# A change to a kernel

A Trainium2 kernel in raw Bass for eight cores. Each change is traced through the code before it is run; then its result is given, and at the end why.

## The inputs

From the reference program:

~~~python
kernel_name = 'mk_seq_postln_d1_jaxref_1024_6d8f92'
def setup_inputs(seed: int = 0):
    np.random.seed(seed)
    _w = jnp.asarray
    def _L0_attn_setup():
        import jax, jax.numpy as jnp
        import numpy as np
        import math
        B, S, DM, H = (4, 4096, 1024, 16)
        HD = DM // H
        key = jax.random.key(seed)
        ks = jax.random.split(key, 5)
        def xavier(k, shape):
            bound = math.sqrt(6.0 / (shape[0] + shape[1]))
            return jax.random.uniform(k, shape, jnp.float32, -bound, bound)
        return {'x': jax.random.normal(ks[0], (B, S, DM), jnp.float32), 'Wq': xavier(ks[1], (DM, DM)), 'Wk': xavier(ks[2], (DM, DM)), 'Wv': xavier(ks[3], (DM, DM)), 'Wfc': xavier(ks[4], (DM, DM))}
    _L0_attn_in = _L0_attn_setup()
    def _L0_ffn_setup():
        import jax, jax.numpy as jnp
        import numpy as np
        B, S, DIM = (4, 4096, 1024)
        BASE_COUPLING = 0.1
        NUM_CYCLES = 3
        def _gelu(x):
            return jax.nn.gelu(x, approximate=False)
        def _coupling_net(h, w1, b1, w2, b2, w3, b3, w4, b4):
            h = _gelu(h @ w1 + b1)
            h = _gelu(h @ w2 + b2)
            h = _gelu(h @ w3 + b3)
            return jax.nn.sigmoid(h @ w4 + b4)
        def _global_net(h, w1, b1, w2, b2, w3, b3):
            h = _gelu(h @ w1 + b1)
            h = _gelu(h @ w2 + b2)
            return jax.nn.sigmoid(h @ w3 + b3)
        def _twist(x):
            o_r, o_i, p_r, p_i = jnp.split(x, 4, axis=-1)
            return jnp.concatenate([p_r, -p_i, -o_r, o_i], axis=-1)
        key = jax.random.key(seed)
        ks = jax.random.split(key, 9)
        d = DIM
        def w(k, fan_in, fan_out):
            return jax.random.normal(k, (fan_in, fan_out), dtype=jnp.float32) / np.sqrt(fan_in).astype(np.float32)
        inp = {'x': jax.random.normal(ks[0], (B, S, d), dtype=jnp.float32)}
        cn_dims = [(d, d), (d, d // 2), (d // 2, d // 4), (d // 4, 1)]
        for i, (a, b) in enumerate(cn_dims):
            inp[f'cn_w{i + 1}'] = w(ks[1 + i], a, b)
            inp[f'cn_b{i + 1}'] = jnp.zeros((b,), dtype=jnp.float32)
        gc_dims = [(d, d // 2), (d // 2, d // 4), (d // 4, 1)]
        for i, (a, b) in enumerate(gc_dims):
            inp[f'gc_w{i + 1}'] = w(ks[5 + i], a, b)
            inp[f'gc_b{i + 1}'] = jnp.zeros((b,), dtype=jnp.float32)
        inp['adaptive_range'] = jnp.full((1,), 0.2, dtype=jnp.float32)
        return inp
    _L0_ffn_in = _L0_ffn_setup()
    _d = {
        "L0_attn_x": _L0_attn_in["x"],
        "L0_attn_Wq": _L0_attn_in["Wq"],
        "L0_attn_Wk": _L0_attn_in["Wk"],
        "L0_attn_Wv": _L0_attn_in["Wv"],
        "L0_attn_Wfc": _L0_attn_in["Wfc"],
        "L0_ffn_cn_w1": _L0_ffn_in["cn_w1"],
        "L0_ffn_cn_b1": _L0_ffn_in["cn_b1"],
        "L0_ffn_cn_w2": _L0_ffn_in["cn_w2"],
        "L0_ffn_cn_b2": _L0_ffn_in["cn_b2"],
        "L0_ffn_cn_w3": _L0_ffn_in["cn_w3"],
        "L0_ffn_cn_b3": _L0_ffn_in["cn_b3"],
        "L0_ffn_cn_w4": _L0_ffn_in["cn_w4"],
        "L0_ffn_cn_b4": _L0_ffn_in["cn_b4"],
        "L0_ffn_gc_w1": _L0_ffn_in["gc_w1"],
        "L0_ffn_gc_b1": _L0_ffn_in["gc_b1"],
        "L0_ffn_gc_w2": _L0_ffn_in["gc_w2"],
        "L0_ffn_gc_b2": _L0_ffn_in["gc_b2"],
        "L0_ffn_gc_w3": _L0_ffn_in["gc_w3"],
        "L0_ffn_gc_b3": _L0_ffn_in["gc_b3"],
        "L0_ffn_adaptive_range": _L0_ffn_in["adaptive_range"],
    }
    _x0 = _d["L0_attn_x"]
    _d["L0_attn_x"] = jax.random.normal(jax.random.fold_in(jax.random.key(seed), 1), (16, 2048, 1024), dtype=_x0.dtype)
    del _x0
    return _d
~~~

## The kernel

This version passes the check below. Parts that the changes do not touch are left out, as marked.

~~~python
import numpy as np
from contextlib import ExitStack
import concourse.bass as bass
import concourse.mybir as mybir
from concourse.bass_utils import run_bass_kernel_spmd
F32 = mybir.dt.float32
BF16 = mybir.dt.bfloat16
AF = mybir.ActivationFunctionType
ALU = mybir.AluOpType
AX = mybir.AxisListType
NCORES = 8
NTOK = 4096
D = 1024
NB = 8
NU = 128
NT = 32
LN_EPS = 1e-5
NEG = -1.0e30
# ... lines 19 to 26 stand in the diff
IDX = {}
def add_dense(kind, a, c, slot=None):
    IDX[(kind, a, c)] = len(DENSE)
    if slot is not None:
        SLOT_D[slot].append(len(DENSE))
    DENSE.append((kind, a, c))
def plan():
    f = 0
    for t in range(NSLOT):
        p, r = t % 16, t // 16
        if t >= LAG_FC and (t - LAG_FC) % 4 == 0 and (t - LAG_FC) // 4 < NT:
            j = (t - LAG_FC) // 4
# ... lines 39 to 46 stand in the diff
                    add_dense("QK"[ch // 8], r, ch % 8, t)
                elif r + 1 < NB:
                    add_dense("V", r + 1, ch % 8, t)
                else:
                    add_dense("Y", 0, ch % 8, t)
        elif r == NB and p in QKV_ORD and f < 8:
            add_dense("Z", 0, f, t)
            f += 1
    for n in range(1, NB):
        for f in range(16):
            add_dense("YZ"[f // 8], n, f % 8)
plan()
N_ATT_DENSE = IDX[("Y", 1, 0)]
EVN, ADDN, BANK, PREV = [], [], [], []
_last = {}
for _i, (_k, _a, _c) in enumerate(DENSE):
    EVN.append((EVN[-1] if EVN else 0) + (0 if _k == "FC" else 1))
    ADDN.append((ADDN[-1] if ADDN else 0) + (1 if _k == "FC" else 0))
# ... lines 65 to 68 left out
def build_nc():
    nc = bass.Bass("TRN2", target_bir_lowering=False)
    es = ExitStack()
    def din(name, shape):
        return nc.dram_tensor(name, shape, F32, kind="ExternalInput")
    dxT = din("xT", [NB, 128, 4096])
    dxr = din("xr", [NTOK, D])
    dwq, dwk, dwv, dwfc = (din(n, [128, 8192]) for n in ("wq", "wk", "wv", "wfc"))
# ... lines 77 to 87 left out
    dout = nc.dram_tensor("out", [NTOK, D], F32, kind="ExternalOutput")
    sD_ = nc.dram_tensor("s_scr", [NT, 128, D], F32, kind="Internal")
    x1D = nc.dram_tensor("x1_scr", [NT, 128, D], BF16, kind="Internal")
    gD = nc.dram_tensor("g_scr", [NB, 1536], F32, kind="Internal")
    vD = nc.dram_tensor("v_scr", [2, 512, D], BF16, kind="Internal")
    BASE = (nc.sbuf_base + 63) // 64 * 64
    def at(name, cols, dtype, o):
        t = nc.alloc_sbuf_tensor_at(name, [128, cols], dtype, offset=BASE + o)
        assert BASE + o + cols * mybir.dt.size(dtype) <= nc.sbuf_top, name
        return t
    wq = at("wq", 8192, BF16, 0)
    wk = at("wk", 8192, BF16, 16384)
    wv = at("wv", 8192, BF16, 32768)
    wfc = at("wfc", 8192, BF16, 49152)
    xT = [at("xT%d" % i, 4096, BF16, 65536 + 8192 * i) for i in range(2)]
    Qs = at("Qs", 4096, BF16, 81920)
    Ks = at("Ks", 4096, BF16, 90112)
# ... lines 105 to 111 stand in the diff
    ident = at("ident_sb", 128, BF16, 179456)
    nm = at("nm", 12, F32, 179712)
    ls = at("ls", 12, F32, 179776)
    rl = at("rl", 12, F32, 179840)
    xr = [at("xr%d" % i, 1024, F32, 180480 + 4096 * i) for i in range(2)]
# ... lines 117 to 123 stand in the diff
    w1 = at("w1", 8192, BF16, 147712)
    w1n = at("w1n", 4096, BF16, 0)
    w2 = at("w2", 4096, BF16, 8192)
    w3 = at("w3", 1024, BF16, 16384)
    w4 = at("w4", 256, BF16, 18432)
    gw1 = at("gw1", 4096, BF16, 18944)
    gw2 = at("gw2", 1024, BF16, 27136)
    gw3 = at("gw3", 256, BF16, 29184)
    gcol = [at("gcol%d" % i, 12, F32, 29696 + 64 * i) for i in range(2)]
    coef = [at("coef%d" % i, 20, F32, 29824 + 128 * i) for i in range(2)]
    ctmp = at("ctmp", 128, F32, 30080)
# ... lines 135 to 141 left out
    tmv = [at("tmv%d" % i, 512, F32, o) for i, o in enumerate((207104, 30720))]
    A1 = [at("A1%d" % i, 512, F32, o) for i, o in enumerate(
        (18944, 20992, 23040, 25088, 27136, 61440, 63488, 205056))]
    G = [at("G%d" % i, 1536, F32, 49152 + 6144 * i) for i in range(2)]
# ... lines 146 to 156 left out
    st = col("st", NT * 12, F32)
    ag = col("ag", NT * 2, F32)
    rs = col("rs", NT, F32)
    vt = col("vt", 4, F32)
    red = col("red", NT * 8, F32)
    mhalf = col("mhalf", 4, F32)
# ... lines 163 to 170 left out
    S = [bank("S0"), bank("S1")]
    TB = bank("T")
    AVB = bank("AV")
    XB = bank("X")
    DB = [bank("D0"), bank("D1"), bank("D2")]
    L2B = [S[0], S[1], TB, AVB]
# ... lines 177 to 181 left out
    def sems(name, k):
        return [sem(name + str(i)) for i in range(k)]
    sDN, sS, sT, sAV, sX, sL2, sL3, sL4, sGP, sCL = (
        sem(n) for n in ("sDN", "sS", "sT", "sAV", "sX", "sL2", "sL3", "sL4", "sGP", "sCL"))
    sEXP, sEV, sPT, sAVe, sXe, sHA, sHB, sH2, sH3, sTH, sFA, sGA = (
        sem(n) for n in ("sEXP", "sEV", "sPT", "sAVe", "sXe", "sHA", "sHB", "sH2", "sH3",
                         "sTH", "sFA", "sGA"))
    sNM, sRC, sNORM, sAVo, sADD, sBN, sAG, sXB, sRED, sG, sM, sV, sA, sFN, sCO, sWN, sGC, sMB, sB = (
        sem(n) for n in ("sNM", "sRC", "sNORM", "sAVo", "sADD", "sBN", "sAG", "sXB", "sRED",
                         "sG", "sM", "sV", "sA", "sFN", "sCO", "sWN", "sGC", "sMB", "sB"))
# ... lines 192 to 198 stand in the diff
    dMK, dID, dPK, dW1, dW2, dG, dGs = (sem(n) for n in ("dMK", "dID", "dPK", "dW1", "dW2", "dG", "dGs"))
    B1C, B2C, B3C, GB1, GB2 = 0, 8, 12, 15, 19
    def tensor_program(te):
        def scores(u):
            b, uu = divmod(u, 16)
            if u == 0:
                te.wait_ge(dMK, 32)
            if uu % 8 == 0:
                te.wait_ge(dQK[uu // 8], (96, 64)[uu // 8] * (b + 1))
            if u >= 2:
                te.wait_ge(sEXP, u - 1)
            for g in range(4):
                o = uu * 512 + g
                mm = te.matmul(S[u % 2][:, g * 128:(g + 1) * 128],
                               bass.AP(QX, o, [[8192, 72], [4, 128]]),
                               bass.AP(KX, uu * 512 + g * 8, [[8192, 72], [32, 16], [1, 8]]),
# ... lines 215 to 226 left out
        def weighted_sum(u):
# ... lines 228 to 230 left out
            if uu == 0:
                te.wait_ge(dVl[b % 2], 256 * (b // 2 + 1))
            te.wait_ge(sPT, u + 1)
            if u >= 1:
                te.wait_ge(sAVe, u)
                te.wait_ge(sAVo, u)
            for g in range(4):
                mm = te.matmul(AVB[:, g * 128:(g + 1) * 128],
# ... lines 239 to 241 left out
            mm.then_inc(sAV, 1)
# ... lines 243 to 250 left out
        def dense(i):
            kind, a, c = DENSE[i]
# ... lines 253 to 256 left out
            if c == 0:
                if kind == "V" and a > 0:
                    te.wait_ge(dXT[a % 2], 16 * ((a + 1) // 2))
                if kind == "FC":
                    if a == 0:
                        te.wait_ge(dWF, 16)
                    te.wait_ge(sAVe, 4 * a + 4)
                    te.wait_ge(sAVo, 4 * a + 4)
                if kind == "Y":
                    te.wait_ge(dX1L[a % 2], 64 * (a // 2 + 1))
                    if a == 0:
                        te.wait_ge(dW1, 16)
# ... lines 269 to 284 stand in the diff
                        l = w1n[:, k * 1024 + c * 128: k * 1024 + c * 128 + 128]
                    else:
                        w = {"Q": wq, "K": wk, "Y": w1, "Z": w1}[kind]
                        kk = k - 4 if kind == "Z" else k
                        l = w[:, kk * 1024 + c * 128: kk * 1024 + c * 128 + 128]
                    r = xT[a % 2][:, k * 512:(k + 1) * 512]
                mm = te.matmul(out, l, r, start=(k == 0), stop=(k == 7))
            mm.then_inc(sDN, 1)
        def layer2(q, ks):
            n, c = divmod(q, 3)
            if ks[0] == 0:
                if q == 0:
                    te.wait_ge(sEXP, NU)
                    te.wait_ge(sPT, NU)
                    te.wait_ge(sAVe, NU)
                    te.wait_ge(sAVo, NU)
# ... lines 301 to 316 left out
        def layer3(q):
            if q == 0:
                te.wait_ge(sXe, NT)
                te.wait_ge(sEV, EVN[N_ATT_DENSE - 1])
                te.wait_ge(sADD, 2 * NT)
# ... lines 322 to 335 left out
        def columns(c):
            if c == 0:
                te.wait_ge(sEV, EVN[IDX[("Z", NB - 1, 7)]])
# ... lines 339 to 366 left out
        for t in range(NSLOT):
            u, ut = t - LAG_S, t - LAG_T
            d = SLOT_D[t]
            if 0 <= u < NU:
                scores(u)
            if 0 <= ut < NU:
                transposes(ut)
            if t in XSLOT:
                x1_transposes(XSLOT[t])
            for i in d[:1]:
                dense(i)
            if 0 <= ut < NU:
# ... lines 379 to 385 stand in the diff
            q = 3 * n
            f = [IDX[("YZ"[i // 8], n + 1, i % 8)] for i in range(16)] if n + 1 < NB else []
            if n > 0:
                for i in f[0:1]:
                    dense(i)
                layer3(q)
                for i in f[1:2]:
                    dense(i)
                layer4(q)
# ... lines 395 to 442 left out
    def scalar_program(a):
# ... lines 444 to 446 left out
                a.wait_ge(sNORM, u - 1)
            for g in range(4):
                j = (u % 3) * 4 + g
                ins = a.activation(Pe[u % 2][:, g * 128:(g + 1) * 128], S[u % 2][:, g * 128:(g + 1) * 128],
                                   AF.Exp, bias=nm[:, j:j + 1], scale=1.0, accum_out=ls[:, j:j + 1])
            ins.then_inc(sEXP, 1)
        def evict(i):
            kind, b, c = DENSE[i]
            src = DB[BANK[i]][:, :]
# ... lines 456 to 464 stand in the diff
                    a.wait_ge(dQK[1], 64 * b)
                a.activation(bass.AP(Qs, c * 32, [[4096, 128], [256, 16], [1, 32]]),
                             src.rearrange("p (u t) -> p u t", u=16), AF.Copy, scale=0.125).then_inc(sEV, 1)
            elif kind == "K":
                a.activation(bass.AP(Ks, c * 32, [[4096, 128], [256, 16], [8, 4], [1, 8]]),
                             src.rearrange("p (u i g) -> p u g i", u=16, g=4), AF.Copy).then_inc(sEV, 1)
            else:
                if b == 0 and kind == "Y" and c == 0:
                    a.wait_ge(sDN, IDX[("V", NB - 1, 7)] + 1)
                if b == 0 and kind == "Z":
                    a.wait_ge(dQK[1], 64 * NB)
                if b == 1:
                    a.wait_ge(sS, NU)
                if b >= 2:
                    a.wait_ge(sA, 16 * (b - 1))
                dst = (yY if kind == "Y" else zZ)[b % 2]
                a.activation(dst[:, c * 512:(c + 1) * 512], src, AF.Copy).then_inc(sEV, 1)
        def evict_pt(u):
            a.wait_ge(sT, u + 1)
            if u >= 2:
                a.wait_ge(sAV, u - 1)
            a.activation(PT[u % 2][:, :], TBh[:, 0:512], AF.Copy).then_inc(sPT, 1)
# ... lines 487 to 498 stand in the diff
            if j >= 2:
                a.wait_ge(sRED, j - 1)
                a.wait_ge(dX1[j % 2], 16 * (j // 2))
            a.activation(x1T[j % 2][:, :], XBh[:, :], AF.Copy).then_inc(sXe, 1)
        def gelu_first(n, k):
            q = 3 * n
            a.wait_ge(sEV, EVN[IDX[("Y", n, k)]])
            if q >= 2:
                a.wait_ge(sL2, q - 1)
            else:
                a.wait_ge(sAV, NU)
            a.activation(h1[q % 2][:, k * 512:(k + 1) * 512], yY[n % 2][:, k * 512:(k + 1) * 512],
                         AF.Gelu, bias=pk[:, B1C + k:B1C + k + 1]).then_inc(sHA, 1)
        def gelu_next(q, k):
# ... lines 513 to 517 left out
            src = A1[k] if c == 1 else tmp[k % 4]
            a.activation(h1[q % 2][:, k * 512:(k + 1) * 512], src[:, :], AF.Gelu, bias=pk[:, B1C + k:B1C + k + 1]).then_inc(sHB, 1)
# ... lines 520 to 542 left out
        def tanh_columns(c0, c1):
            a.wait_ge(sCL, c1)
            a.activation(thc[:, c0 * 4:c1 * 4], bass.AP(DB[0], c0 * 8, [[512, 128], [2, (c1 - c0) * 4]]),
                         AF.Tanh, bias=cc[:, 0:1], scale=0.5).then_inc(sTC, 1)
        def final_a_last(i):
            cf = coef[(NB - 1) % 2]
            if i == 0:
                a.wait_ge(sCF, NB)
# ... lines 551 to 556 left out
        def final_a(j):
            n, i = divmod(j, 4)
            cf = coef[n % 2]
            a.wait_ge(sCF, n + 1)
# ... lines 561 to 567 left out
        def gelu_global(out, src, w, colbase):
            for m in range(w):
                ins = a.activation(out[:, m * 2:m * 2 + 2], src[:, m * 2:m * 2 + 2], AF.Gelu,
                                   bias=pk[:, colbase + m:colbase + m + 1])
            ins.then_inc(sGA, 1)
        for t in range(NSLOT):
            u, ut = t - LAG_S, t - LAG_T
            d = SLOT_D[t] if (SLOT_D[t] and DENSE[SLOT_D[t][0]][0] != "FC") else []
            if 0 <= ut < NU:
                evict_pt(ut)
            if 0 <= u < NU:
                exps(u)
            if t in XSLOT and t < NSLOT - 4:
# ... lines 581 to 595 stand in the diff
        for n in range(NB):
            q = 3 * n
            f = [IDX[("YZ"[i // 8], n + 1, i % 8)] for i in range(16)] if n + 1 < NB else []
            prev = [4 * (n - 1) + i for i in range(3)] if n > 0 else []
            more = n + 1 < NB
            if n > 0:
                for i in f[0:1]:
                    evict(i)
# ... lines 604 to 700 left out
    def vector_program(v):
# ... lines 702 to 707 left out
                            AX.X, ALU.max, negate=True).then_inc(sNM, 1)
        def normalise(u):
            j = (u % 3) * 4
            v.wait_ge(sEXP, u + 1)
            v.reciprocal(rl[:, j:j + 4], ls[:, j:j + 4]).then_inc(sRC, 1)
            v.wait_ge(sRC, u + 1)
            if u >= 3:
                v.wait_ge(sT, u - 2)
# ... lines 716 to 721 stand in the diff
            if h == 0:
                v.wait_ge(dXR[j % 2], 16 * (j // 2 + 1))
                if j == 0:
                    v.wait_ge(dVq, 64)
                if j >= 2:
                    v.wait_ge(dSst[j % 2], 16 * (j // 2))
            v.tensor_tensor(sT_[j % 2][:, h * 512:(h + 1) * 512], DB[BANK[i]][:, :],
                            xr[j % 2][:, h * 512:(h + 1) * 512], ALU.add).then_inc(sADD, 1)
        def statistics(j):
            for h in range(2):
                v.wait_ge(sADD, 2 * j + 1 + h)
                v.bn_stats(st[:, j * 12 + h * 6: j * 12 + h * 6 + 6],
                           sT_[j % 2][:, h * 512:(h + 1) * 512]).then_inc(sBN, 1)
            v.wait_ge(sBN, 2 * j + 2)
            v.bn_aggr(ag[:, j * 2:j * 2 + 2], st[:, j * 12:j * 12 + 12]).then_inc(sAG, 1)
        def x1_bf(j):
# ... lines 738 to 740 left out
            v.tensor_scalar(x1b[j % 2][:, :], sT_[j % 2][:, :], ag[:, j * 2:j * 2 + 1], rs[:, j:j + 1],
                            ALU.subtract, ALU.mult).then_inc(sXB, 1)
        def token_sum(j):
            v.wait_ge(sXe, j + 1)
            v.tensor_reduce(red[:, j * 8:j * 8 + 8], x1T[j % 2][:, :].rearrange("p (k t) -> p k t", k=8),
                            AX.X, ALU.add).then_inc(sRED, 1)
        def coupling(q):
# ... lines 748 to 751 left out
            v.tensor_scalar(G[n % 2][:, c * 512:(c + 1) * 512], th[:, :], cc[:, 3:4],
                            cc[:, 4 + n // 4:5 + n // 4], ALU.mult, ALU.add).then_inc(sG, 1)
        def cycle_two(n):
            g1 = G[n % 2][:, 0:512]
            y, z = yY[n % 2], zZ[n % 2]
            v.wait_ge(sG, 3 * n + 1)
            v.wait_ge(sEV, EVN[IDX[("Z", n, 7)]])
            if n >= 1:
                v.wait_ge(sHB, 16 * n)
            for k in range(9):
                if k < 8:
                    if k >= 4:
                        v.wait_ge(sA, 16 * n + k - 3)
                    v.tensor_tensor(tmp[k % 4][:, :], z[:, k * 512:(k + 1) * 512], g1, ALU.mult).then_inc(sM, 1)
                if k >= 1:
                    v.wait_ge(sM, 16 * n + k)
                    v.tensor_tensor(A1[k - 1][:, :], tmp[(k - 1) % 4][:, :],
                                    y[:, (k - 1) * 512:k * 512], ALU.add).then_inc(sA, 1)
        def second_product(n, ks):
            g1 = G[n % 2][:, 0:512]
            y, z = yY[n % 2], zZ[n % 2]
            for k in list(ks) + [ks[-1] + 1]:
                if k in ks:
                    if 8 * n + k >= 2:
                        v.wait_ge(sB, 8 * n + k - 1)
                    v.tensor_tensor(tmv[k % 2][:, :], y[:, k * 512:(k + 1) * 512], g1, ALU.mult).then_inc(sMB, 1)
                if k - 1 in ks:
                    v.wait_ge(sMB, 8 * n + k)
                    v.wait_ge(sM, 16 * n + 8)
                    v.tensor_tensor(z[:, (k - 1) * 512:k * 512], z[:, (k - 1) * 512:k * 512],
                                    tmv[(k - 1) % 2][:, :], ALU.subtract).then_inc(sB, 1)
        def cycle_three(n):
            g2 = G[n % 2][:, 512:1024]
# ... lines 785 to 787 left out
            for k in range(9):
                if k < 8:
# ... lines 790 to 794 left out
                    v.tensor_tensor(tmp[k % 4][:, :], z[:, k * 512:(k + 1) * 512], g2, ALU.mult).then_inc(sM, 1)
                if k >= 1:
                    v.wait_ge(sM, u0 + k)
                    v.tensor_tensor(tmp[(k - 1) % 4][:, :], tmp[(k - 1) % 4][:, :],
                                    A1[k - 1][:, :], ALU.add).then_inc(sA, 1)
        def final_v(j):
            n, i = divmod(j, 4)
            cf = coef[n % 2]
            v.wait_ge(sFA, j + 1)
            o, s = oT[j % 3], sL[j % 3]
            v.scalar_tensor_tensor(o[:, 0:512], s[:, 512:1024], cf[:, 4 + i:5 + i], o[:, 0:512],
                                   ALU.mult, ALU.add)
            v.scalar_tensor_tensor(o[:, 512:1024], s[:, 0:512], cf[:, 8 + i:9 + i], o[:, 512:1024],
                                   ALU.mult, ALU.add).then_inc(sFN, 1)
        for i in range(14):
            v.wait_ge(dF[i % 4], 16 * (i // 4 + 1))
# ... lines 811 to 817 stand in the diff
        v.tensor_scalar(cc[:, 0:1], pk[:, 14:15], 0.5, None, ALU.mult)
# ... lines 819 to 841 stand in the diff
                v.wait_ge(sDN, IDX[("Q", NB - 1, 7)] + 1)
                v.tensor_scalar(w1n[:, :], w1[:, 4096:8192], -1.0, None, ALU.mult).then_inc(sWN, 1)
        def coupling_columns(c0, c1):
            v.wait_ge(sTC, 1 + c0 // 2)
            if c0 == 0:
                v.wait_ge(sCF, NB - 2)
            v.tensor_scalar(gcol[(NB - 1) % 2][:, c0 * 4:c1 * 4], thc[:, c0 * 4:c1 * 4], cc[:, 3:4],
                            cc[:, 4 + (NB - 1) // 4:5 + (NB - 1) // 4], ALU.mult, ALU.add).then_inc(sGZ, 1)
        def final_v_last(i):
# ... lines 851 to 853 left out
            v.scalar_tensor_tensor(o[:, 0:512], s[:, 512:1024], cf[:, 4 + i:5 + i], o[:, 0:512],
                                   ALU.mult, ALU.add)
            v.scalar_tensor_tensor(o[:, 512:1024], s[:, 0:512], cf[:, 8 + i:9 + i], o[:, 512:1024],
                                   ALU.mult, ALU.add).then_inc(sFN, 1)
        v.wait_ge(sRED, NT)
        v.tensor_reduce(gsum[:, :], bass.AP(red, 0, [[NT * 8, 128], [128, 2], [1, 8], [8, 16]]),
                        AX.X, ALU.add).then_inc(sRED, 1)
        v.wait_ge(sRED, NT + 1)
        v.tensor_scalar(bass.AP(gc, 0, [[16, 128], [1, 2], [2, 8]]),
                        bass.AP(gsum, 0, [[16, 128], [8, 2], [1, 8]]),
# ... lines 864 to 866 left out
        v.tensor_scalar(cc[:, 4:6], gth[:, :], cc[:, 2:3], 0.1, ALU.mult, ALU.add).then_inc(sCO, 1)
# ... lines 868 to 885 left out
        final_v(4 * (NB - 2) + 1)
        coupling_columns(2, 3)
        final_v(4 * (NB - 2) + 2)
        final_v(4 * (NB - 2) + 3)
        for i in range(4):
            final_v_last(i)
    def gpsimd_program(g):
        def load_x(b):
# ... lines 894 to 900 stand in the diff
        def rstd(j):
            g.wait_ge(sAG, j + 1)
            g.tensor_scalar(vt[:, 0:1], ag[:, j * 2 + 1:j * 2 + 2], LN_EPS, None, ALU.add)
            g.drain()
            g.tensor_tensor(rs[:, j:j + 1], vt[:, 0:1], mhalf[:, 0:1], ALU.pow).then_inc(sRS, 1)
        def coefficients(n):
            cf, gg = coef[n % 2], gcol[n % 2]
            g1, g2, g3 = gg[:, 0:4], gg[:, 4:8], gg[:, 8:12]
            r = rs[:, 4 * n:4 * n + 4]
            def w(i):
                return ctmp[:, 4 * i:4 * i + 4]
            def stc(o):
# ... lines 913 to 918 stand in the diff
            g.tensor_tensor(w(2), r, r, ALU.mult)
            g.tensor_tensor(w(6), r, agc(0), ALU.mult)
# ... lines 921 to 980 stand in the diff
        g.memset(mhalf[:, :], -0.5)
        g.memset(V2[0][:, 4096:4160], 0.0)
        g.memset(V2[1][:, 4096:4160], 0.0).then_inc(sPAD, 1)
        g.drain()
        load_x(1)
# ... lines 986 to 1006 stand in the diff
        def load_xr(j):
            if j >= 2:
                s.wait_ge(sADD, 2 * j - 2)
            s.dma_start(xr[j % 2][:, :], dxr.ap()[j * 128:(j + 1) * 128, :]).then_inc(dXR[j % 2], 16)
        def store_v(v):
            b, tt = divmod(v, 4)
            s.wait_ge(sEV, EVN[IDX[("V", b, 2 * tt + 1)]])
# ... lines 1014 to 1027 stand in the diff
                s.dma_start(bass.AP(V2[b % 2], h * 8 * 4160, [[4160, 8], [256, 16], [1, 256]]),
                            bass.AP(vD, (b % 2) * 512 * D + (2 * (h % 8) + h // 8) * 256,
                                    [[4096, 8], [32768, 16], [1, 256]])).then_inc(dVl[b % 2], 16)
        def shuffle(src, dst, half, c0=0, nc_=8):
            for par in range(2):
                s.dma_start(bass.AP(dst, half * 4096 + par * 256 + c0 * 32, [[8192, 64], [512, 8], [1, nc_ * 32]]),
                            bass.AP(src, par * 64 * 4096 + half * 2048 + c0 * 32,
                                    [[4096, 64], [256, 8], [1, nc_ * 32]])
                            ).then_inc(dQK[half], 16)
        def load_x1(n):
            b = IDX[("Z", n - 2, 7)] if n >= 2 else IDX[("K", 6 + n, 7)]
            s.wait_ge(sDN, b + 1)
            s.wait_ge(dX1[0], 32 * (n + 1))
            s.wait_ge(dX1[1], 32 * (n + 1))
            for i in range(4):
                s.dma_start(bass.AP(xT[n % 2], i * 128, [[4096, 128], [512, 8], [1, 128]]),
                            bass.AP(x1D, (4 * n + i) * 128 * D, [[D, 128], [128, 8], [1, 128]])
                            ).then_inc(dX1L[n % 2], 16)
        def load_s(j):
            if j >= 3:
                s.wait_ge(sFN, j - 2)
            else:
                s.wait_ge(sXB, NT)
                s.wait_ge(dSst[0], 16 * (NT // 2))
                s.wait_ge(dSst[1], 16 * (NT // 2))
# ... lines 1053 to 1057 left out
        def gather_g(n):
            s.wait_ge(sG, 3 * n + 3)
            if n >= 2:
                s.wait_ge(sCF, n - 1)
            s.dma_start(gD.ap()[n:n + 1, :], G[n % 2][0:1, :]).then_inc(dGs, 16)
            s.wait_ge(dGs, 16 * (n + 1))
            s.dma_start(gcol[n % 2][:, :], bass.AP(gD, n * 1536, [[1, 128], [128, 12]]),
                        allow_slow_non_contiguous=True).then_inc(dG, 16)
        for i in range(14):
            if i >= 4:
                s.wait_ge(sCV, i - 3)
# ... lines 1069 to 1100 stand in the diff
                s.wait_ge(sS, 16 * (b - 1) + 8)
                shuffle(Qs, QX, 0)
            if 1 <= b < NB and p == 7:
                s.wait_ge(sEV, EVN[IDX[("K", b, 3)]])
                s.wait_ge(sS, 16 * (b - 1) + 8)
                shuffle(Ks, KX, 0, 0, 4)
            if 1 <= b < NB and p == 10:
                s.wait_ge(sEV, EVN[IDX[("K", b, 7)]])
                shuffle(Ks, KX, 0, 4, 4)
            if 1 <= b < NB and p == 12:
# ... lines 1111 to 1117 stand in the diff
                s.dma_start(sD_.ap()[j], sT_[j % 2][:, :]).then_inc(dSst[j % 2], 16)
                if j + 2 < NT:
                    load_xr(j + 2)
            if t - 1 in XSLOT:
                j = XSLOT[t - 1]
                s.wait_ge(sXe, j + 1)
                s.dma_start(x1D.ap()[j], x1T[j % 2][:, :]).then_inc(dX1[j % 2], 16)
            if t == 112:
                load_x1(0)
# ... lines 1127 to 1187 left out
def kernel(**inputs):
# ... lines 1189 to 1205 left out
    com = {
        "wq": kmajor(f("L0_attn_Wq").T), "wk": kmajor(f("L0_attn_Wk").T),
        "wv": kmajor(f("L0_attn_Wv").T), "wfc": kmajor(f("L0_attn_Wfc").T[:, PERM]),
# ... lines 1209 to 1231 left out
~~~

## The check

Each version is built for the chip and then run in the instruction-level simulator with its race detector on. The run must end, and the outputs must be finite and agree with the reference within bounds. A version can fail by a data race, a semaphore race, a deadlock, NaN or inf, wrong values, a read of memory that it has not written, or a refusal by the build. The simulator fills memory that was never written with NaN and refuses most reads of bytes that still belong to an earlier tile.

## Change 1, to the kernel above

~~~diff
--- before.py
+++ after.py
@@ -19,8 +19,10 @@
 LAG_S = 12
 LAG_T = 14
 LAG_FC = 19
-XSLOT = {LAG_FC + 4 * j + (4 if j < NT - 2 else 2): j for j in range(NT)}
-NSLOT = 147
+XSLOT = {LAG_FC + 4 * j + (4 if j < NT - 2 else 3): j for j in range(NT)}
+AV_ACT = (0, 1)
+R0 = [3] * 4 + [2] * 10 + [0] * 2
+NSLOT = 148
 QKV_ORD = {0: 0, 1: 1, 2: 2, 4: 3, 5: 4, 6: 5, 8: 6, 9: 7, 10: 8, 12: 9, 13: 10, 14: 11}
 DENSE = []
 SLOT_D = [[] for _ in range(NSLOT)]
@@ -39,8 +41,8 @@
             add_dense("FC", j, 0, t)
             add_dense("FC", j, 1, t)
         elif r == 0:
-            for ch in (2 * p, 2 * p + 1):
-                add_dense("QKVV"[ch // 8], ch // 24, ch % 8, t)
+            for ch in range(sum(R0[:p]), sum(R0[:p + 1])):
+                add_dense("VQKV"[ch // 8], ch // 24, ch % 8, t)
         elif r < NB and p in QKV_ORD:
             for ch in (2 * QKV_ORD[p], 2 * QKV_ORD[p] + 1):
                 if ch < 16:
@@ -105,7 +107,7 @@
     QX = at("QX", 8192, BF16, 98304)
     KX = at("KX", 8192, BF16, 114688)
     V2 = [at("V2%d" % i, 4160, BF16, 131072 + 8320 * i) for i in range(2)]
-    attT = at("attT", 4096, BF16, 164096)
+    attT = at("attT", 2048, BF16, 164096)
     Pe = [at("Pe%d" % i, 512, BF16, 172288 + 1024 * i) for i in range(2)]
     Pn = [at("Pn%d" % i, 512, BF16, 174336 + 1024 * i) for i in range(3)]
     PT = [at("PT%d" % i, 512, BF16, 177408 + 1024 * i) for i in range(2)]
@@ -117,7 +119,7 @@
     sT_ = [at("s%d" % i, 1024, F32, 188672 + 4096 * i) for i in range(2)]
     x1b = [at("x1b%d" % i, 1024, BF16, 196864 + 2048 * i) for i in range(2)]
     x1T = [at("x1T%d" % i, 1024, BF16, 200960 + 2048 * i) for i in range(2)]
-    Vs = [at("Vs%d" % i, 1024, BF16, 205056 + 2048 * i) for i in range(2)]
+    Vs = [at("Vs%d" % i, 1024, BF16, o) for i, o in enumerate((205056, 207104, 168192, 170240))]
     Vp = [at("Vp%d" % i, 1024, BF16, o) for i, o in enumerate(
         [164096 + 2048 * i for i in range(4)] + [188672 + 2048 * i for i in range(4)])]
     F0 = [at("F0%d" % i, 2048, F32, o) for i, o in enumerate((147712, 155904, 139392, 49152))]
@@ -192,7 +194,7 @@
     sCV = sem("sCV")
     sRS, sCF, sPAD = sem("sRS"), sem("sCF"), sem("sPAD")
     sTC, sGZ, dSZ, dOZ = sem("sTC"), sem("sGZ"), sems("dSZ", 4), sem("dOZ")
-    dXT, dQK, dVs, dVl = sems("dXT", 2), sems("dQK", 2), sems("dVs", 2), sems("dVl", 2)
+    dXT, dQK, dVs, dVl = sems("dXT", 2), sems("dQK", 2), sems("dVs", 4), sems("dVl", 2)
     dF, dWF, dVq = sems("dF", 4), sem("dWF"), sem("dVq")
     dXR, dSst, dX1, dX1L = sems("dXR", 2), sems("dSst", 2), sems("dX1", 2), sems("dX1L", 2)
     dSL, dO = sems("dSL", 3), sems("dO", 3)
@@ -269,16 +271,16 @@
                 if kind == "Z" and a == 0:
                     te.wait_ge(sWN, 1)
             if a == 0 and kind in "QK" and c % 2 == 0:
-                te.wait_ge(sCV, (3 if kind == "Q" else 7) + c // 2)
+                te.wait_ge(sCV, (7 if kind == "Q" else 11) + c // 2)
             if a == 0 and kind == "V":
-                te.wait_ge(sCV, 12 + 2 * (c % 2))
+                te.wait_ge(sCV, 4 + 2 * (c % 2))
             out = DB[BANK[i]][:, :]
             for k in range(8):
                 if kind == "V":
                     l = bass.AP(xT[a % 2], k * 512 + c // 2, [[4096, 128], [4, 128]])
                     r = wv[:, k * 1024 + (c % 2) * 512: k * 1024 + (c % 2) * 512 + 512]
                 elif kind == "FC":
-                    l = attT[:, (a % 4) * 1024 + k * 128: (a % 4) * 1024 + k * 128 + 128]
+                    l = attT[:, (a % 2) * 1024 + k * 128: (a % 2) * 1024 + k * 128 + 128]
                     r = wfc[:, k * 1024 + c * 512: k * 1024 + c * 512 + 512]
                 else:
                     if kind == "Z" and k < 4:
@@ -379,7 +381,7 @@
                 weighted_sum(ut)
             for i in d[1:]:
                 dense(i)
-            if t == NSLOT - 3:
+            if t == NSLOT - 4:
                 dense(N_ATT_DENSE)
                 layer2(0, range(8))
         for n in range(NB):
@@ -456,9 +458,9 @@
             a.wait_ge(sDN, i + 1)
             if kind == "V":
                 v = 4 * b + c // 2
-                if v >= 10:
-                    a.wait_ge(dVs[v % 2], 16 * (v // 2 - 2))
-                dst = Vp[v] if v < 8 else Vs[v % 2]
+                if v >= 8:
+                    a.wait_ge(dVs[v % 4], 16 * (b - 1))
+                dst = Vp[v] if v < 8 else Vs[v % 4]
                 a.activation(dst[:, (c % 2) * 512: (c % 2) * 512 + 512], src, AF.Copy).then_inc(sEV, 1)
             elif kind == "Q":
                 if c == 0 and b >= 1:
@@ -487,12 +489,12 @@
         def evict_av(u):
             j = u // 4
             a.wait_ge(sAV, u + 1)
-            if u % 4 == 0 and j >= 4:
-                a.wait_ge(sDN, IDX[("FC", j - 4, 1)] + 1)
-            a.activation(bass.AP(attT, (j % 4) * 1024 + (u % 4) * 32, [[4096, 64], [8, 4], [128, 8], [1, 8]]),
+            if u % 4 == 0 and j >= 2:
+                a.wait_ge(sDN, IDX[("FC", j - 2, 1)] + 1)
+            a.activation(bass.AP(attT, (j % 2) * 1024 + (u % 4) * 32, [[2048, 64], [8, 4], [128, 8], [1, 8]]),
                          bass.AP(AVB, 0, [[512, 64], [128, 4], [8, 8], [1, 8]]), AF.Copy).then_inc(sAVe, 1)
-            a.activation(bass.AP(attT, 64 * 4096 + (j % 4) * 1024 + (u % 4) * 32,
-                                 [[4096, 64], [8, 4], [128, 8], [1, 8]]),
+            a.activation(bass.AP(attT, 64 * 2048 + (j % 2) * 1024 + (u % 4) * 32,
+                                 [[2048, 64], [8, 4], [128, 8], [1, 8]]),
                          bass.AP(AVB, 64, [[512, 64], [128, 4], [8, 8], [1, 8]]), AF.Copy).then_inc(sAVo, 1)
         def evict_x1(j):
             a.wait_ge(sX, j + 1)
@@ -581,15 +583,15 @@
                 evict_x1(XSLOT[t])
             for i in d[:1]:
                 evict(i)
-            if 0 <= ut < NU:
+            if 0 <= ut < NU and (t - LAG_FC) % 4 in AV_ACT:
                 evict_av(ut)
             for i in d[1:]:
                 evict(i)
-            if t == NSLOT - 5:
+            if t == NSLOT - 6:
                 a.wait_ge(dPK, 16)
                 for k in range(8):
                     gelu_first(0, k)
-            if t == NSLOT - 3:
+            if t == NSLOT - 4:
                 evict(N_ATT_DENSE)
             if t in XSLOT and t >= NSLOT - 4:
                 evict_x1(XSLOT[t])
@@ -716,6 +718,16 @@
             v.tensor_tensor(Pn[u % 3][:, :].rearrange("p (g t) -> p g t", g=4),
                             Pe[u % 2][:, :].rearrange("p (g t) -> p g t", g=4),
                             bass.AP(rl, j, [[12, 128], [1, 4], [0, 128]]), ALU.mult).then_inc(sNORM, 1)
+        def evict_av(u):
+            j = u // 4
+            v.wait_ge(sAV, u + 1)
+            if u % 4 == 0 and j >= 2:
+                v.wait_ge(sDN, IDX[("FC", j - 2, 1)] + 1)
+            v.tensor_copy(bass.AP(attT, (j % 2) * 1024 + (u % 4) * 32, [[2048, 64], [8, 4], [128, 8], [1, 8]]),
+                          bass.AP(AVB, 0, [[512, 64], [128, 4], [8, 8], [1, 8]])).then_inc(sAVe, 1)
+            v.tensor_copy(bass.AP(attT, 64 * 2048 + (j % 2) * 1024 + (u % 4) * 32,
+                                  [[2048, 64], [8, 4], [128, 8], [1, 8]]),
+                          bass.AP(AVB, 64, [[512, 64], [128, 4], [8, 8], [1, 8]])).then_inc(sAVo, 1)
         def residual(i):
             _, j, h = DENSE[i]
             v.wait_ge(sDN, i + 1)
@@ -811,7 +823,7 @@
             if i < 2:
                 v.tensor_copy(xT[0][:, i * 2048:(i + 1) * 2048], F0[i % 4][:, :]).then_inc(sCV, 1)
             else:
-                w = (wq, wk, wv)[(i - 2) // 4]
+                w = (wv, wq, wk)[(i - 2) // 4]
                 v.tensor_copy(bass.AP(w, (i - 2) % 4 * 256, [[8192, 128], [1024, 8], [1, 256]]),
                               F0[i % 4][:, :].rearrange("p (k c) -> p k c", k=8)).then_inc(sCV, 1)
         v.wait_ge(dPK, 16)
@@ -819,23 +831,30 @@
         v.tensor_scalar(cc[:, 1:2], pk[:, 21:22], 0.5, None, ALU.mult)
         v.tensor_scalar(cc[:, 2:3], pk[:, 22:23], 0.7, None, ALU.mult)
         v.tensor_scalar(cc[:, 3:4], pk[:, 22:23], 0.3, None, ALU.mult).then_inc(sCO, 1)
+        late = []
         for t in range(NSLOT):
             u, ut = t - LAG_S, t - LAG_T
             fc = SLOT_D[t] if (SLOT_D[t] and DENSE[SLOT_D[t][0]][0] == "FC") else []
             if 0 <= u < NU:
                 negmax(u)
+            if 0 <= u - 1 < NU:
+                normalise(u - 1)
+            for i in late[1:]:
+                residual(i)
+            if late:
+                statistics(DENSE[late[0]][1])
             for i in fc[:1]:
                 residual(i)
-            if 0 <= u - 1 < NU:
-                normalise(u - 1)
-            for i in fc[1:]:
-                residual(i)
-            if fc:
-                statistics(DENSE[fc[0]][1])
-            jx = t - LAG_FC - 1
+            late = fc
+            jx = t - LAG_FC - 2
             if jx >= 0 and jx % 4 == 0 and jx // 4 < NT:
                 x1_bf(jx // 4)
-            if t - 1 in XSLOT:
+            if 0 <= ut < NU and (t - LAG_FC) % 4 not in AV_ACT:
+                evict_av(ut)
+            jr = t - LAG_FC - 7
+            if jr >= 0 and jr % 4 == 0 and jr // 4 < NT - 2:
+                token_sum(jr // 4)
+            if t - 1 in XSLOT and XSLOT[t - 1] >= NT - 2:
                 token_sum(XSLOT[t - 1])
             if t == 119:
                 v.wait_ge(dW1, 16)
@@ -894,7 +913,7 @@
             if b == 1:
                 g.wait_ge(sCV, 14)
             if b == 2:
-                g.wait_ge(sDN, IDX[("V", 0, 7)] + 1)
+                g.wait_ge(sDN, IDX[("K", 0, 7)] + 1)
             if b >= 3:
                 g.wait_ge(sDN, IDX[("K", b - 2, 7)] + 1)
             g.dma_start(xT[b % 2][:, :], dxT.ap()[b]).then_inc(dXT[b % 2], 16)
@@ -913,6 +932,10 @@
                 return bass.AP(st, 48 * n + o, [[NT * 12, 128], [12, 4]])
             def agc(o):
                 return bass.AP(ag, 8 * n + o, [[NT * 2, 128], [2, 4]])
+            def two(i):
+                return bass.AP(ctmp, 4 * i, [[128, 128], [4, 2], [1, 4]])
+            def both(i):
+                return bass.AP(ctmp, 4 * i, [[128, 128], [0, 2], [1, 4]])
             g.wait_ge(sAG, 4 * n + 4)
             g.tensor_tensor(w(0), stc(7), stc(10), ALU.add)
             g.tensor_tensor(w(1), stc(1), stc(4), ALU.add)
@@ -921,60 +944,55 @@
             g.drain()
             g.tensor_tensor(w(3), w(0), w(1), ALU.subtract)
             g.tensor_tensor(w(4), w(2), agc(1), ALU.mult)
-            g.drain()
-            g.tensor_tensor(w(5), w(3), r, ALU.mult)
-            g.drain()
-            g.tensor_scalar(w(10), w(5), 0.25, None, ALU.mult)
-            g.drain()
-            g.tensor_tensor(w(11), w(10), w(10), ALU.mult)
-            g.drain()
-            g.tensor_tensor(w(12), w(4), w(11), ALU.subtract)
+            g.tensor_scalar(w(31), w(6), -1.0, None, ALU.mult)
+            g.drain()
+            g.tensor_tensor(w(7), w(3), r, ALU.mult)
+            g.drain()
+            g.tensor_scalar(w(8), w(7), 0.25, None, ALU.mult)
+            g.drain()
+            g.tensor_tensor(w(9), w(8), w(8), ALU.mult)
+            g.tensor_tensor(w(28), w(31), w(8), ALU.subtract)
+            g.tensor_tensor(w(29), w(6), w(8), ALU.subtract)
+            g.drain()
+            g.tensor_tensor(w(5), w(4), w(9), ALU.subtract)
             if n + 1 < NB:
                 g.wait_ge(dG, 16 * (n + 1))
             else:
                 g.wait_ge(sGZ, 1)
-            g.tensor_tensor(w(7), g1, g2, ALU.mult)
-            g.tensor_tensor(w(8), g1, g2, ALU.add)
-            g.drain()
-            g.tensor_scalar(w(9), w(7), -1.0, 1.0, ALU.mult, ALU.add)
-            g.tensor_scalar(w(13), w(7), -1.0, 2.0, ALU.mult, ALU.add)
+            g.tensor_tensor(w(10), g1, g2, ALU.mult)
+            g.tensor_tensor(w(12), g1, g2, ALU.add)
+            g.drain()
+            g.tensor_scalar(w(11), w(10), -1.0, 2.0, ALU.mult, ALU.add)
+            g.tensor_scalar(w(14), w(10), -1.0, 1.0, ALU.mult, ALU.add)
+            g.tensor_scalar(w(13), w(12), -1.0, None, ALU.mult)
             g.drain()
             if n + 1 == NB:
                 g.wait_ge(sGZ, 2)
-            g.tensor_tensor(w(14), g3, w(8), ALU.mult)
-            g.tensor_tensor(w(15), g3, w(9), ALU.mult)
-            g.drain()
-            g.tensor_tensor(w(16), w(13), w(14), ALU.subtract)
-            g.tensor_tensor(w(17), w(8), w(15), ALU.add)
-            g.drain()
-            g.tensor_tensor(w(18), w(16), w(16), ALU.mult)
-            g.tensor_tensor(w(19), w(17), w(17), ALU.mult)
-            g.tensor_tensor(w(26), w(16), w(17), ALU.add)
-            g.tensor_tensor(w(27), w(17), w(16), ALU.subtract)
-            g.drain()
-            g.tensor_tensor(w(18), w(18), w(4), ALU.mult)
-            g.tensor_tensor(w(19), w(19), w(12), ALU.mult)
-            g.tensor_tensor(w(20), w(16), r, ALU.mult)
-            g.tensor_tensor(w(21), w(17), r, ALU.mult)
-            g.tensor_tensor(w(28), w(17), w(10), ALU.mult)
-            g.drain()
-            g.tensor_tensor(w(18), w(18), w(19), ALU.add)
-            g.tensor_tensor(w(26), w(26), w(6), ALU.mult)
-            g.tensor_tensor(w(27), w(27), w(6), ALU.mult)
-            g.drain()
-            g.tensor_scalar(w(18), w(18), 0.0, LN_EPS, ALU.max, ALU.add)
-            g.tensor_tensor(w(26), w(26), w(28), ALU.add)
-            g.tensor_tensor(w(24), w(27), w(28), ALU.subtract)
-            g.tensor_scalar(w(22), w(21), -1.0, None, ALU.mult)
-            g.drain()
-            g.tensor_scalar(w(23), w(26), -1.0, None, ALU.mult)
-            g.tensor_tensor(w(25), w(18), mhalf[:, :], ALU.pow)
+            g.tensor_tensor(two(15), two(13), bass.AP(gg, 8, [[12, 128], [0, 2], [1, 4]]), ALU.mult)
+            g.drain()
+            g.tensor_tensor(two(17), two(11), two(15), ALU.add)
+            g.drain()
+            g.tensor_tensor(two(19), two(17), two(17), ALU.mult)
+            g.drain()
+            g.tensor_tensor(two(19), two(19), two(4), ALU.mult)
+            g.tensor_tensor(w(30), w(17), w(31), ALU.mult)
+            g.tensor_tensor(two(0), two(28), both(18), ALU.mult)
+            g.drain()
+            g.tensor_tensor(w(26), w(19), w(20), ALU.add)
+            g.tensor_tensor(two(21), two(17), bass.AP(rs, 4 * n, [[NT, 128], [0, 2], [1, 4]]), ALU.mult)
+            g.drain()
+            g.tensor_scalar(w(26), w(26), 0.0, LN_EPS, ALU.max, ALU.add)
+            g.tensor_tensor(two(24), two(0), both(30), ALU.add)
+            g.tensor_scalar(w(23), w(22), -1.0, None, ALU.mult)
+            g.drain()
+            g.tensor_tensor(w(27), w(26), mhalf[:, :], ALU.pow)
             g.drain()
             if n >= 2:
                 g.wait_ge(sFN, 4 * (n - 1))
             g.tensor_tensor(cf[:, :].rearrange("p (a b) -> p a b", a=5),
-                            bass.AP(ctmp, 80, [[128, 128], [4, 5], [1, 4]]),
-                            bass.AP(ctmp, 100, [[128, 128], [0, 5], [1, 4]]), ALU.mult).then_inc(sCF, 1)
+                            bass.AP(ctmp, 84, [[128, 128], [4, 5], [1, 4]]),
+                            bass.AP(ctmp, 108, [[128, 128], [0, 5], [1, 4]]), ALU.mult).then_inc(sCF, 1)
+        g.wait_ge(sCV, 6)
         g.dma_start(QX[64:72, :], dmu.ap()).then_inc(dMK, 16)
         g.dma_start(KX[64:72, :], dmw.ap()).then_inc(dMK, 16)
         g.dma_start(ident[:, :], did.ap()).then_inc(dID, 16)
@@ -986,21 +1004,22 @@
         g.wait_ge(dVl[0], 256)
         g.dma_start(wfc[:, :], dwfc.ap()).then_inc(dWF, 16)
         for t in range(NSLOT):
-            if t % 16 == 13 and t // 16 + 2 < NB:
-                load_x(t // 16 + 2)
+            if t % 16 == 0 and 2 <= t // 16 + 1 < NB:
+                load_x(t // 16 + 1)
             if t == 52:
                 g.dma_start(w1[:, :], dw1.ap()).then_inc(dW1, 16)
+            jf = t - LAG_FC - 1
+            if jf >= 0 and jf % 4 == 0 and jf // 4 < NT:
+                rstd(jf // 4)
             if t == 128:
                 g.wait_ge(sDN, IDX[("K", NB - 1, 7)] + 1)
                 g.dma_start(w2[:, :], dw2.ap()).then_inc(dW2, 16)
                 g.dma_start(w3[:, :], dw3.ap()).then_inc(dW2, 16)
                 g.dma_start(w4[:, :], dw4.ap()).then_inc(dW2, 16)
+            if t == 132:
                 g.dma_start(gw1[:, :], dgw1.ap()).then_inc(dW2, 16)
                 g.dma_start(gw2[:, :], dgw2.ap()).then_inc(dW2, 16)
                 g.dma_start(gw3[:, :], dgw3.ap()).then_inc(dW2, 16)
-            jf = t - LAG_FC
-            if jf >= 0 and jf % 4 == 0 and jf // 4 < NT:
-                rstd(jf // 4)
         for n in range(NB):
             coefficients(n)
     def sync_program(s):
@@ -1014,14 +1033,14 @@
             if b >= 2 and tt == 0:
                 s.wait_ge(dVl[b % 2], 256 * (b // 2))
             s.dma_start(bass.AP(vD, (b % 2) * 512 * D + tt * 64, [[4096, 128], [256, 16], [1, 64]]),
-                        (Vp[v] if v < 8 else Vs[v % 2])[:, :].rearrange("p (h d) -> p h d", h=16)
-                        ).then_inc(dVq if b == 1 else dVs[v % 2], 16)
+                        (Vp[v] if v < 8 else Vs[v % 4])[:, :].rearrange("p (h d) -> p h d", h=16)
+                        ).then_inc(dVq if b == 1 else dVs[v % 4], 16)
         def gather_v(b):
             if b == 1:
                 s.wait_ge(dVq, 64)
             else:
-                s.wait_ge(dVs[0], 32 * max(b, 1))
-                s.wait_ge(dVs[1], 32 * max(b, 1))
+                for i in range(4):
+                    s.wait_ge(dVs[i], 16 * max(b, 1))
             if b >= 2:
                 s.wait_ge(sAV, 16 * (b - 1))
             for h in range(16):
@@ -1069,32 +1088,31 @@
             if i < 2:
                 src = bass.AP(dxT, i * 2048, [[4096, 128], [1, 2048]])
             else:
-                src = bass.AP((dwq, dwk, dwv)[(i - 2) // 4], (i - 2) % 4 * 256, [[8192, 128], [1024, 8], [1, 256]])
+                src = bass.AP((dwv, dwq, dwk)[(i - 2) // 4], (i - 2) % 4 * 256, [[8192, 128], [1024, 8], [1, 256]])
             s.dma_start(F0[i % 4][:, :], src).then_inc(dF[i % 4], 16)
+            if i >= 10:
+                store_v(i - 10)
+        gather_v(0)
         s.dma_start(pk[:, :], dpk.ap()).then_inc(dPK, 16)
         for t in range(NSLOT):
             p, b = t % 16, t // 16
             if t == 14:
                 load_xr(0)
                 load_xr(1)
-            if t == 4:
+            if t == 6:
                 s.wait_ge(sEV, EVN[IDX[("Q", 0, 7)]])
                 shuffle(Qs, QX, 0)
                 shuffle(Qs, QX, 1)
-            if t == 8:
+            if t == 10:
                 s.wait_ge(sEV, EVN[IDX[("K", 0, 7)]])
                 shuffle(Ks, KX, 0, 0, 4)
                 shuffle(Ks, KX, 0, 4, 4)
                 shuffle(Ks, KX, 1)
-            if 9 <= t <= 16:
-                store_v(t - 9)
-            if t == 13:
-                gather_v(0)
-            if t == 17:
-                gather_v(1)
+            if 11 <= t <= 14:
+                store_v(t - 7)
             if 1 <= b < NB - 1 and p in (11, 13, 14, 15):
                 store_v(4 * b + 4 + (11, 13, 14, 15).index(p))
-            if 2 <= b < NB and p == 0:
+            if 1 <= b < NB and p == 3:
                 gather_v(b)
             if 1 <= b < NB and p == 5:
                 s.wait_ge(sEV, EVN[IDX[("Q", b, 7)]])
@@ -1111,7 +1129,7 @@
                 s.wait_ge(sS, 16 * b)
                 shuffle(Qs, QX, 1)
                 shuffle(Ks, KX, 1)
-            jf = t - LAG_FC - 1
+            jf = t - LAG_FC - 2
             if jf >= 0 and jf % 4 == 0 and jf // 4 < NT:
                 j = jf // 4
                 s.wait_ge(sADD, 2 * j + 2)
~~~

### Trace

1. Hunks in order:
 - XSLOT (last two offsets 3), AV_ACT, R0, NSLOT 148.
 - Batch 0 order becomes V, Q, K, V1.
 - attT shrinks to 2048 columns, two slots. Vs goes to four buffers, two of them in attT's old tail. dVs becomes four semaphores.
 - Tensor: sCV thresholds, attT `a % 2`, slot NSLOT-4.
 - Scalar: V wait, AV eviction on half the slots, NSLOT-6.
 - Vector: a new `evict_av`, cast order wv, wq, wk, later residual, x1_bf and token_sum.
 - GpSimd: load_x, rstd and gw loads move; `coefficients` is rewritten.
 - Sync: early stores and gather_v(0), moved shuffles, gathers and s stores.

2. Slots. `R0` sums to 12+20+0 = 32, so ch runs 0..31: V0, Q0, K0, V1. Q0 ends in slot 5, K0 in slot 9, V1 in slot 13. XSLOT: j=29 at 139, j=30 at 142, j=31 at 146; FC 31 is at 143. NSLOT-6 = 142 and NSLOT-4 = 144, the same slots as the old 147-5 and 147-3.

3. Casts. i=0,1 are x, 2..5 wv, 6..9 wq, 10..13 wk. V0 waits 4 or 6: columns 0..511 need casts 2,3 (sCV 4), the rest 4,5 (sCV 6). Q c=0 waits 7, c=6 waits 10; K c=6 waits 14. Each threshold matches the piece it reads.

4. Does Sync block itself at `store_v(i - 10)`? At i=10 it waits for the eviction of V0 c=1, which needs sCV 6. Loads 0..10 are already issued, and ACT writes Vp without a wait for v < 8. No cycle. gather_v(0) waits dVs[0..3] ≥ 16, one store each. pk follows; Vector needs it only after its casts.

5. F0[3] lies at 49152, inside wfc. With gather_v(0) early, could wfc land before cast 11 has read F0[3]? GpSimd issues wfc after `load_x(1)`, whose `g.wait_ge(sCV, 14)` precedes it on the same queue. V2[1] covers F0[2] (139392..147584); gather_v(1) waits dVq 64, from V1 evictions, behind K0's sCV 14. Both are ordered.

6. Buffers. attT takes 164096..168192, Vs[2] 168192..170240, Vs[3] to 172288, where Pe0 starts. Vp[2], Vp[3] share the last two. v=10 waits dVs[2] ≥ 16*(2-1), the store of Vp[2]; v=12 (b=3) waits 32, the store of v=8. gather_v(2) waits 32, gather_v(7) waits 112 = seven batches (batch 1 counts on dVq). attT over Vp[0], Vp[1]: weighted_sum(0) waits dVl[0], behind the stores.

7. Who evicts AV? (t-19)%4 = (u-5)%4, so ACT takes u%4 = 1,2 and Vector u%4 = 3,0; each of 0..127 has exactly one owner, u=127 at slot 141 on Vector. Two engines now increment sAVe and sAVo. Can increments swap? Eviction u waits sAV u+1, and weighted_sum(u) waits sAVe ≥ u and sAVo ≥ u, so both increments of u-1 precede anything of u. The order is total. The same chain keeps AVB, a single bank, from being read by both engines or written meanwhile; the Trainium skill's PSUM page makes such an overlap an error.

8. attT reuse. Vector at u=4j waits FC(j-2,1). ACT at 4j+1 has no such wait, but its weighted_sum waits sAVe 4j+1, which passes only after Vector's wait. The new patterns use row 2048 and start at `64 * 2048` for partition 64; column (j%2)*1024+(u%4)*32+8g+128h matches FC's read. A VectorE read of PSUM fp32 with bf16 written to SBUF is legal by that page.

9. Vector deadlock test at FC slot t=19+4j. Residual h0 needs FC's first dense, before weighted_sum in that slot. h1 is in slot t+1 after normalise, needing only Tensor slot t. statistics follows, rstd is GpSimd t+1, x1_bf Vector t+2, x1_transposes t+4 (t+3 at the end). Vector evict_av at t+2 and t+3 follows x1_bf, which waits on nothing in Tensor slot t+2 that is printed; lines 738 to 740 are not shown. For j=31: residuals 143/144, x1_bf 145, transposes 146, token_sum 147. All fit.

10. token_sum runs at 26+4j: j=29 at 142, then 30 at 143, 31 at 147, so sRED still counts in order. ACT evict_x1(j) at 23+4j needs token_sum(j-2) at 18+4j. Sync stores s at 21+4j; j=31 at 145. load_xr still waits sADD.

11. GpSimd loads. load_x(2) at t=16 waits K(0,7), now the last reader of xT[0]. load_x(b), b≥3, waits K(b-2,7), dense in slot 16(b-2)+9, before t=16(b-1). gw loads at 132 come after the K(7,7) wait at 128. Counts on dW2 are still six DMAs; its waits are not printed.

12. gather_v(b) at 16b+3 waits sAV 16(b-1), reached at slot 16b-3; the first consumer is slot 16b+14. store_v of batch b+1 waits the gather of b-1, 256*((b+1)//2); for b+1=2 that is dVl[0] 256. Stores of batch b+1 come at p=11..15 after gather_v(b), so a dVs wait cannot be met by a later batch.

13. coefficients by hand, with A=w4, d=w8, m=w6, B=w5=A-d². w17 = 2-P-g3·S = a; w18 = S+g3(1-P) = b. w19+w20 = a²A+b²B. w0 = b(-m-d), w1 = b(m-d), w30 = -am. So w24 = -(a+b)m-bd and w25 = (b-a)m-bd, the old 23 and 24. w21=ar, w22=br, w23=-br. The last read starts at 84 = w21, the factor at 108 = w27. Values agree.

14. Its drains: w9, w28 and w29 follow the drain after w8; w5 follows w9's; w20 is drained before w26; w30 and two(0) before two(24); w22 before w23. g3 is read after sGZ 2. two(i) spans columns 4i..4i+7, and i=28 ends at 119, inside 128. No stale pair was found.

15. Weighing: no fault followed from the printed lines. The riskiest new access is the attT write shared by ACT and Vector, closed by `te.wait_ge(sAVe, u)` and `te.wait_ge(sAVo, u)` before each weighted_sum. What remains is risk in unprinted aliases and dW2 waits. The forecast is a pass.

Verdict before the run: it passes the check (chance of passing: 80 in 100).

### Result

The version passed the check. It also gave the right result on a Trainium2 chip.

## Why change 1 passed

A near version failed with a data race:

~~~text
RaceCondition: Single-core race (core 0)
WRITE(xT0_47) without proper synchronization with prior op READ(xT0_47) which is PE instruction #177, but this WRITE is only synchronized with PE instructions through #64. The current op is SDMA packets on SWDGE queue 0 (qPoolDynamic) engines 0,1,2,3,4,5,6,7,8,9,10,11,12,13,14,15 (#5 on engine 0).
Prior Instruction I-372 :  PE Matmult out=[dt.float32@D1_set:[[512, 128], [1, 512]]] in=[dt.bfloat16@xT0_47_set:[[4096, 128], [1, 512]], dt.bfloat16@wk_44_set+768:[[8192, 128], [1, 128]]] start_tensor_calc=True stop_tensor_calc=False tile_size=(128, 128) tile_position=(0, 0) 
[cut]
~~~

From that version to this one:

~~~diff
--- before.py
+++ after.py
@@ -914,5 +914,5 @@
                 g.wait_ge(sCV, 14)
             if b == 2:
-                g.wait_ge(sDN, IDX[("V", 0, 7)] + 1)
+                g.wait_ge(sDN, IDX[("K", 0, 7)] + 1)
             if b >= 3:
                 g.wait_ge(sDN, IDX[("K", b - 2, 7)] + 1)
~~~

The near version broke at xT[0]. The new order `"VQKV"` puts V0 at dense indices 0 to 7, Q0 at 8 to 15 and K0 at 16 to 23, so K0 is the last reader of xT[0]. `load_x(2)` overwrites that buffer by DMA. GpSimd's loop over t is not synchronised to the other engines' slots; only its waits hold the load back.

This version waits `IDX[("K", 0, 7)] + 1`, which is sDN 24. The near version waited `IDX[("V", 0, 7)] + 1`, now only 8. Its message agrees: eight V chunks of eight matmuls make 64 PE instructions, the stated "through #64". Instruction #177 is the first matmul of K0 chunk 6 (128 + 6·8 + 1), and `wk_44_set+768` is 6·128. Of the other waits printed ahead of that load, `g.wait_ge(dVl[0], 256)` also rests on V0 alone, and the two `sCV` waits count Vector's casts, none of which waits for a K0 matmul.

In the kernel before the change, the order `"QKVV"` gave V0 indices 16 to 23, so the same V line meant 24 and covered every reader.

The deciding rule, from code and message, is that a DMA overwriting the whole of a buffer that only matmuls read must wait for the last of them in issue order. The near version on a chip: not run.

The trace in hindsight. Step 11 decided it: "now the last reader of xT[0]" is exactly what the near version lacked, though step 15 named the shared attT write as riskiest instead. Step 9 left open lines 738 to 740 and step 11 the dW2 waits; the pass in the simulator shows no fault there on that run, and the chip run gave the right result. The added `g.wait_ge(sCV, 6)` was not examined.

To carry over. When a change reorders the consumers of a buffer, recompute each refill's wait as a semaphore count and check that it covers the new last reader; a wait left on the old last consumer may now release the DMA early.
